# Move of the LN2 transpose output to another PSUM bank, with a new order for the TensorE and ScalarE steps of the pipelined group body

A Trainium2 kernel in raw Bass, reviewed for correctness before it was run.

## The reference

~~~python
import numpy as np
import jax
import jax.numpy as jnp
def _softmax(x, axis=-1):
    return jax.nn.softmax(x, axis=axis)
def _gelu(x):
    return jax.nn.gelu(x, approximate=True)
def _silu(x):
    return jax.nn.silu(x)
def _sigmoid(x):
    return jax.nn.sigmoid(x)
def _layernorm(x, axis=-1, eps=1e-05):
    m = jnp.mean(x, axis=axis, keepdims=True)
    v = jnp.var(x, axis=axis, keepdims=True)
    return (x - m) / jnp.sqrt(v + eps)
def _scatter_add(tgt, idx, src, axis=0):
    return tgt.at[idx].add(src)
def _segment_sum(src, seg, n):
    return jax.ops.segment_sum(src, seg, n)
kernel_name = 'mk_metaformer_d1_conv_nhwc256_r4_6ef7ac'
def setup_inputs(seed: int=0):
    np.random.seed(seed)
    _w = jnp.asarray
    def _rec_inputs():
        import jax
        import jax.numpy as jnp
        _gk = jax.random.key(seed)
        x = -9.26e-05 + 0.9999 * jax.random.normal(jax.random.fold_in(_gk, 1), (4, 48, 48, 64), jnp.float32)
        return x
    x = _rec_inputs()
    def _L0_conv_setup():
        import jax, jax.numpy as jnp
        import numpy as np
        DIM = 64
        HEADS = 8
        HD = DIM // HEADS
        WS = (8, 8)
        DS = (2, 2)
        SH = (4, 4)
        TW = (WS[0] * DS[0], WS[1] * DS[1])
        SCALE = HD ** (-0.5)
        N = WS[0] * WS[1]
        def _rope2(t):
            G, wh, ww, hd = t.shape
            da = hd // 2
            half = da // 2
            inv = 1.0 / 10000.0 ** (jnp.arange(half, dtype=jnp.float32) / half)
            def cs(n):
                ang = jnp.arange(n, dtype=jnp.float32)[:, None] * inv
                return (jnp.cos(ang), jnp.sin(ang))
            cH, sH = cs(wh)
            cW, sW = cs(ww)
            def rot(u, c, s):
                u1, u2 = (u[..., :half], u[..., half:])
                return jnp.concatenate([u1 * c - u2 * s, u1 * s + u2 * c], axis=-1)
            th = rot(t[..., :da], cH[None, :, None, :], sH[None, :, None, :])
            tw = rot(t[..., da:], cW[None, None, :, :], sW[None, None, :, :])
            return jnp.concatenate([th, tw], axis=-1)
        def _build_mask(H, W):
            img = np.zeros((H, W), dtype=np.float32)
            h_sl = (slice(0, -WS[0]), slice(-WS[0], -SH[0]), slice(-SH[0], None))
            w_sl = (slice(0, -WS[1]), slice(-WS[1], 0), slice(0, None))
            cnt = 0
            for hs in h_sl:
                for wsl in w_sl:
                    img[hs, wsl] = cnt
                    cnt += 1
            nH, nW = (H // TW[0], W // TW[1])
            mw = img.reshape(nH, TW[0], nW, TW[1]).transpose(0, 2, 1, 3).reshape(-1, TW[0], TW[1])
            Bm = mw.shape[0]
            mw = mw.reshape(Bm, WS[0], DS[0], WS[1], DS[1]).transpose(0, 1, 3, 2, 4).reshape(Bm, N, DS[0] * DS[1]).transpose(0, 2, 1).reshape(Bm * DS[0] * DS[1], N)
            am = np.where(mw[:, None, :] != mw[:, :, None], -np.inf, 0.0).astype(np.float32)
            return jnp.asarray(am)
        key = jax.random.key(seed)
        k1, k2, k3 = jax.random.split(key, 3)
        x = jax.random.normal(k1, (4, 48, 48, DIM), dtype=jnp.float32)
        W_qkv = jax.random.normal(k2, (DIM, 3 * DIM), dtype=jnp.float32) * 0.02
        b_qkv = jnp.zeros((3 * DIM,), dtype=jnp.float32)
        W_proj = jax.random.normal(k3, (DIM, DIM), dtype=jnp.float32) * 0.02
        b_proj = jnp.zeros((DIM,), dtype=jnp.float32)
        return {'x': x, 'W_qkv': W_qkv, 'b_qkv': b_qkv, 'W_proj': W_proj, 'b_proj': b_proj}
    _L0_conv_all = _L0_conv_setup()
    _L0_conv_in = {k: v for k, v in _L0_conv_all.items() if k in ('W_qkv', 'b_qkv', 'W_proj', 'b_proj')}
    del _L0_conv_all
    def _L0_ffn_setup():
        import jax, jax.numpy as jnp
        import numpy as np
        N_EXPERTS = 8
        TOP_K = 2
        key = jax.random.key(seed)
        ks = jax.random.split(key, 5)
        B, T, C, E, H = (8, 512, 64, 8, 682)
        scale = 1.0 / np.sqrt(C)
        return {'x': jax.random.normal(ks[0], (B, T, C), dtype=jnp.float32), 'router_w': jax.random.normal(ks[1], (E, C), dtype=jnp.float32) * scale, 'w1': jax.random.normal(ks[2], (E, H, C), dtype=jnp.float32) * scale, 'w2': jax.random.normal(ks[3], (E, C, H), dtype=jnp.float32) * (1.0 / np.sqrt(H)), 'w3': jax.random.normal(ks[4], (E, H, C), dtype=jnp.float32) * scale}
    _L0_ffn_all = _L0_ffn_setup()
    _L0_ffn_in = {k: v for k, v in _L0_ffn_all.items() if k in ('router_w', 'w1', 'w2', 'w3')}
    del _L0_ffn_all
    return {'x': x, 'L0_conv_W_qkv': _L0_conv_in['W_qkv'], 'L0_conv_b_qkv': _L0_conv_in['b_qkv'], 'L0_conv_W_proj': _L0_conv_in['W_proj'], 'L0_conv_b_proj': _L0_conv_in['b_proj'], 'L0_ffn_router_w': _L0_ffn_in['router_w'], 'L0_ffn_w1': _L0_ffn_in['w1'], 'L0_ffn_w2': _L0_ffn_in['w2'], 'L0_ffn_w3': _L0_ffn_in['w3']}
def reference(x, L0_conv_W_qkv, L0_conv_b_qkv, L0_conv_W_proj, L0_conv_b_proj, L0_ffn_router_w, L0_ffn_w1, L0_ffn_w2, L0_ffn_w3):
    import jax
    import jax.numpy as jnp
    def _L0_conv_ref(x, W_qkv, b_qkv, W_proj, b_proj):
        import jax, jax.numpy as jnp
        import numpy as np
        DIM = 64
        HEADS = 8
        HD = DIM // HEADS
        WS = (8, 8)
        DS = (2, 2)
        SH = (4, 4)
        TW = (WS[0] * DS[0], WS[1] * DS[1])
        SCALE = HD ** (-0.5)
        N = WS[0] * WS[1]
        def _rope2(t):
            G, wh, ww, hd = t.shape
            da = hd // 2
            half = da // 2
            inv = 1.0 / 10000.0 ** (jnp.arange(half, dtype=jnp.float32) / half)
            def cs(n):
                ang = jnp.arange(n, dtype=jnp.float32)[:, None] * inv
                return (jnp.cos(ang), jnp.sin(ang))
            cH, sH = cs(wh)
            cW, sW = cs(ww)
            def rot(u, c, s):
                u1, u2 = (u[..., :half], u[..., half:])
                return jnp.concatenate([u1 * c - u2 * s, u1 * s + u2 * c], axis=-1)
            th = rot(t[..., :da], cH[None, :, None, :], sH[None, :, None, :])
            tw = rot(t[..., da:], cW[None, None, :, :], sW[None, None, :, :])
            return jnp.concatenate([th, tw], axis=-1)
        def _build_mask(H, W):
            img = np.zeros((H, W), dtype=np.float32)
            h_sl = (slice(0, -WS[0]), slice(-WS[0], -SH[0]), slice(-SH[0], None))
            w_sl = (slice(0, -WS[1]), slice(-WS[1], 0), slice(0, None))
            cnt = 0
            for hs in h_sl:
                for wsl in w_sl:
                    img[hs, wsl] = cnt
                    cnt += 1
            nH, nW = (H // TW[0], W // TW[1])
            mw = img.reshape(nH, TW[0], nW, TW[1]).transpose(0, 2, 1, 3).reshape(-1, TW[0], TW[1])
            Bm = mw.shape[0]
            mw = mw.reshape(Bm, WS[0], DS[0], WS[1], DS[1]).transpose(0, 1, 3, 2, 4).reshape(Bm, N, DS[0] * DS[1]).transpose(0, 2, 1).reshape(Bm * DS[0] * DS[1], N)
            am = np.where(mw[:, None, :] != mw[:, :, None], -np.inf, 0.0).astype(np.float32)
            return jnp.asarray(am)
        Bs, H, W, C = x.shape
        nH, nW = (H // TW[0], W // TW[1])
        nWm = nH * nW * DS[0] * DS[1]
        B_ = Bs * nWm
        Bwin = Bs * nH * nW
        mask = _build_mask(H, W)
        qkv = x.reshape(Bs * H * W, C) @ W_qkv + b_qkv
        qkv = qkv.reshape(B_, N, 3, HEADS, HD).transpose(2, 0, 3, 1, 4)
        q, k, v = (qkv[0], qkv[1], qkv[2])
        q = _rope2(q.reshape(-1, WS[0], WS[1], HD)).reshape(B_, HEADS, N, HD)
        k = _rope2(k.reshape(-1, WS[0], WS[1], HD)).reshape(B_, HEADS, N, HD)
        attn = jnp.einsum('bhnd,bhmd->bhnm', q * SCALE, k)
        attn = attn.reshape(Bs, nWm, HEADS, N, N) + mask[None, :, None, :, :]
        attn = jax.nn.softmax(attn, axis=-1).reshape(B_, HEADS, N, N)
        out = jnp.einsum('bhnm,bhmd->bhnd', attn, v)
        out = out.transpose(0, 2, 1, 3).reshape(B_, N, C)
        out = out.reshape(Bwin, DS[0] * DS[1], N, C).transpose(0, 2, 1, 3)
        out = out.reshape(Bwin, WS[0], WS[1], DS[0], DS[1], C).transpose(0, 1, 3, 2, 4, 5).reshape(Bwin, TW[0], TW[1], C)
        out = out.reshape(Bs, nH, nW, TW[0], TW[1], C).transpose(0, 1, 3, 2, 4, 5).reshape(Bs, H, W, C)
        out = jnp.roll(out, shift=(SH[0], SH[1]), axis=(1, 2))
        out = out.reshape(Bs * H * W, C) @ W_proj + b_proj
        return out.reshape(Bs, H, W, C)
    def _L0_ffn_ref(x, router_w, w1, w2, w3):
        import jax, jax.numpy as jnp
        import numpy as np
        N_EXPERTS = 8
        TOP_K = 2
        B, T, C = x.shape
        flat = x.reshape(-1, C)
        logits = flat @ router_w.T
        probs = jax.nn.softmax(logits, axis=-1)
        topk_probs, topk_idx = jax.lax.top_k(probs, TOP_K)
        topk_probs = topk_probs / (jnp.sum(topk_probs, axis=-1, keepdims=True) + 1e-09)
        onehot = jax.nn.one_hot(topk_idx, N_EXPERTS, dtype=flat.dtype)
        gates = jnp.einsum('nk,nke->ne', topk_probs, onehot)
        h1 = jnp.einsum('nc,ehc->neh', flat, w1)
        h3 = jnp.einsum('nc,ehc->neh', flat, w3)
        h = jax.nn.silu(h1) * h3
        y = jnp.einsum('neh,ech->nec', h, w2)
        out = jnp.einsum('ne,nec->nc', gates, y)
        return out.reshape(B, T, C)
    def _gn(v, G=32, eps=1e-05):
        B_, H_, W_, C_ = v.shape
        g = v.reshape(B_, H_, W_, G, C_ // G)
        m = jnp.mean(g, axis=(1, 2, 4), keepdims=True)
        s = jnp.var(g, axis=(1, 2, 4), keepdims=True)
        return ((g - m) / jnp.sqrt(s + eps)).reshape(v.shape)
    def _ln_c(v, eps=1e-06):
        m = jnp.mean(v, axis=-1, keepdims=True)
        s = jnp.var(v, axis=-1, keepdims=True)
        return (v - m) / jnp.sqrt(s + eps)
    def _ln_t(v, eps=1e-05):
        m = jnp.mean(v, axis=-1, keepdims=True)
        s = jnp.var(v, axis=-1, keepdims=True)
        return (v - m) / jnp.sqrt(s + eps)
    def _to_tokens(v):
        B_, H_, W_, C_ = v.shape
        return v.reshape(B_, H_ * W_, C_)
    def _from_tokens(t, like):
        return t.reshape(like.shape)
    x = x + _L0_conv_ref(_ln_c(x), L0_conv_W_qkv, L0_conv_b_qkv, L0_conv_W_proj, L0_conv_b_proj)
    t = _to_tokens(x)
    t = t + _L0_ffn_ref(_ln_t(t), L0_ffn_router_w, L0_ffn_w1, L0_ffn_w2, L0_ffn_w3)
    x = _from_tokens(t, x)
    return x
_drawn_inputs = setup_inputs
def setup_inputs(seed=0):
    import zlib
    import numpy as np
    out = dict(_drawn_inputs(seed))
    spreads = {'L0_conv_b_qkv': (0.0, 0.1), 'L0_conv_b_proj': (0.0, 0.1)}
    factors = {'L0_conv_W_qkv': 3.032}
    for name, (base, spread) in spreads.items():
        noise = np.random.default_rng([zlib.crc32(name.encode()), seed]).standard_normal(out[name].shape)
        drawn = base * np.exp(spread * noise) if base else spread * noise
        out[name] = jnp.asarray(drawn.astype(out[name].dtype))
    for name, factor in factors.items():
        out[name] = (out[name] * factor).astype(out[name].dtype)
    return out
~~~

## The kernel before

This version passed the check below.

Parts that the change does not touch are left out, as marked.

~~~python
from contextlib import ExitStack
import numpy as np
import concourse.bass as bass
from concourse import mybir
F32 = mybir.dt.float32
BF16 = mybir.dt.bfloat16
U32 = mybir.dt.uint32
U16 = mybir.dt.uint16
I32 = mybir.dt.int32
ALU = mybir.AluOpType
ACT = mybir.ActivationFunctionType
AX = mybir.AxisListType.X
P = 128
BATCH, SIDE, C = 4, 48, 64
HEADS, HD = 8, 8
WIN, DIL, SHIFT = 8, 2, 4
N = WIN * WIN
TOKENS = BATCH * SIDE * SIDE
TILES = TOKENS // P
PER_IMAGE = SIDE * SIDE // N
G = 4
GROUPS = TILES // G
QKV = 3 * C
E, H = 8, 682
FULL = H // P
REST = H - FULL * P
CHUNKS = FULL + 1
assert CHUNKS == 6
WCOLS = CHUNKS * P
RING = 4
HELD = 3
SLOTS = 384
SUB = SLOTS // P
EARLY = (1, 1, 1, 0, 0, 0)
OWN = 3
BEHIND = OWN + 2
SKIP = [EARLY.count(e) * SLOTS for e in range(E)]
REGION = TOKENS + SLOTS + max(SKIP)
MAX_TILES = 2 * TOKENS // SLOTS + E + len(EARLY)
assert EARLY[-1] == 0 and len(EARLY) == OWN + 3
ROW = C + 2
EPS_C, EPS_T = 1e-6, 1e-5
BIG = -1.0e30
THIRD, THIRD_SHIFT = 171, 9
assert SUB == 3 and all(x * THIRD >> THIRD_SHIFT == x // SUB for x in range(TOKENS // P + SUB + 1))
MASKED_PER_IMAGE = PER_IMAGE // 3
MASK_TILE = BATCH * (PER_IMAGE - MASKED_PER_IMAGE) // 2
LAG_SCORE, LAG_MAX, LAG_PT, LAG_PV, LAG_PV2, LAG_PROJ = 4, 4, 5, 5, 6, 8
GT = G * P
FILL_GROUPS = 5
DRAIN_GROUPS = 4
LAST_SENT = 4
FIRST_LAST = GROUPS - LAST_SENT
LAST_UNMASKED = FILL_GROUPS + E - 1
assert (LAST_UNMASKED + 1) * G == MASK_TILE + LAG_SCORE
FIRST_TILES = 5 * G
K_IDENT, K_ROPE, K_SUM, K_HEAD, K_VMASK, K_IOTA, K_BASE, K_SKIP, K_TIL = 0, 128, 256, 384, 388, 390, 398, 406, 414
K_COLS = 422
W_QK, W_V, W_BIAS, W_VBIAS = 0, 128, 192, 194
W_COLS = 195
B_IDENT, B_TRI, B_ONES, B_MASK = 0, 128, 256, 384
B_COLS = 448
def build(nc, x_win, x_res, w_qkv, w_proj, router, w13, w2, kf, kb, tok_id, pad_rows, out):
    ctx = ExitStack()
    with ctx:
        def sb(name, shape, dt=F32):
            return ctx.enter_context(nc.sbuf_tensor(name, shape, dt))
        def sem(name):
            return ctx.enter_context(nc.semaphore(name))
        rows_dram = nc.dram_tensor("expert_rows", (E * REGION, ROW), U32, kind="Internal").ap()
        x_all = sb("x_all", [P, TILES, C])
        res_all = sb("res_all", [P, TILES, C])
        wqkv_sb = sb("wqkv_sb", [P, W_COLS])
        wproj_sb = sb("wproj_sb", [C + 1, C])
        router_sb = sb("router_sb", [P, 2 * E])
        w2_sb = sb("w2_sb", [P, E, CHUNKS, C])
        consts = sb("consts", [P, K_COLS])
        constb = sb("constb", [P, B_COLS], BF16)
        tok_sb = sb("tok_sb", [P, TILES])
        pad_sb = sb("pad_sb", [P, SUB, ROW], U32)
        ident = consts[:, K_IDENT:K_IDENT + P]
# ... lines 82 to 101 left out
        xn = sb("xn", [P, G, 2, C])
        xt = sb("xt", [P, GT])
        q_st = sb("q_st", [P, GT])
        k_st = sb("k_st", [P, GT])
# ... lines 106 to 137 left out
        group_sum = sb("group_sum", [P, E])
        place = sb("place", [P, G, E])
        place2 = sb("place2", [P, G, 2, E])
        slot_f = sb("slot_f", [P, G, 2])
        slot_u = sb("slot_u", [P, 2 + LAST_SENT, G, 2], U32)
        filled = sb("filled", [P, E])
        unused = sb("unused", [P, E])
        late_base = sb("late_base", [P, E])
        cnt_f = sb("cnt_f", [P, E])
        cnt_i = sb("cnt_i", [P, E], I32)
        til_i = sb("til_i", [P, E], I32)
        til_s = sb("til_s", [P, E], I32)
        til_f = sb("til_f", [P, E])
        til_m = sb("til_m", [P, E])
        ends_f = sb("ends_f", [P, E])
        zero8 = sb("zero8", [P, E])
        minus_half = sb("minus_half", [P, G])
        ends_i = sb("ends_i", [P, E], I32)
        ends_mf = sb("ends_mf", [P, E])
        ends_m = sb("ends_m", [P, E], I32)
        padrow_f = sb("padrow_f", [P, E])
        padrow_i = sb("padrow_i", [P, E], I32)
        w13_sb = sb("w13_sb", [P, E, CHUNKS, P])
        xin = sb("xin", [P, SUB, C + ROW], U32)
        meta = sb("meta", [P, MAX_TILES + 1, SUB, 2], U32)
        token = sb("token", [P, SUB], U32)
        xs = sb("xs", [P, SLOTS])
        gate_h = sb("gate_h", [P, RING, SLOTS])
        hid = sb("hid", [P, CHUNKS, SLOTS])
        y_t = sb("y_t", [C, SLOTS])
        spare = sb("spare", [P, E])
        y_odd = sb("y_odd", [C, SLOTS])
        y_out = sb("y_out", [P, SUB, C])
        y_mid = sb("y_mid", [P, SUB - 1, C])
        y_early = sb("y_early", [P, OWN, SUB, C])
        banks = ctx.enter_context(nc.psum_tensor("bank", [P, 8, 512], F32))
        ps = [banks[:, i, :] for i in range(8)]
        ps_proj = ps[0][:, 0:G * C]
        ps_log = ps[1][:, 0:G * E]
        ps_xn2t = ps[6][:, 0:2 * P]
        ps_pos = ps[6][:, 2 * P:2 * P + G * E]
        ps_bias = ps[3][C:C + 1, 0:C]
        ps_pt = ps[4]
        ps_pv = ps[5][:, 0:G * 72]
        ps_q = ps_v = ps[6]
        ps_xt = ps_k = ps_sum = ps[7]
        ps_ot = ps[7][0:C, :]
        ps_filled = ps[6][:, 2 * P + G * E:2 * P + (G + 1) * E]
        ps_cnt = ps[6][:, 2 * P + (G + 1) * E:2 * P + (G + 2) * E]
        ps_h = [ps[2 * r][:, 0:SLOTS] for r in range(RING)]
        ps_g = [ps[2 * r + 1][:, 0:SLOTS] for r in range(RING)]
        rest = banks[:, 2 * (FULL % RING):2 * (FULL % RING) + 2, 0:SLOTS // 2]
        ps_x = ps_h[2]
        ps_y = ps_h[3]
        ps_yt = [ps_g[2][:, c * C:(c + 1) * C] for c in range(SUB)]
        ps_yt_all = ps_g[2][:, 0:SUB * C].rearrange("p (a c) -> p a c", c=C)
        ps_yt_mid = ps_g[2][:, C:SUB * C].rearrange("p (a c) -> p a c", c=C)
        c_in, cb_in = sem("float_consts_in"), sem("other_consts_in")
        x_in, res_in, rest_in = sem("first_x_in"), sem("first_residual_in"), sem("rest_in")
        s_half = sem("minus_half_set")
        s_dummy = sem("dummy_rows_stored")
        w_in, wr_in, we_in = sem("w_qkv_in"), sem("w_proj_and_router_in"), sem("expert_weights_in")
        init_s = sem("init_done")
        s_bias, s_biased = sem("v_bias_projected"), sem("proj_bias_done")
        s1sum, s1mean, s1c, s1sq, s1var, s1vare, s1rstd, s1xn = [sem("ln1_" + n) for n in ("sum", "mean", "c", "sq", "var", "vare", "rstd", "xn")]
        s_xt, s_xtc = sem("xt_ps"), sem("xt_sb")
        s_qk, s_qst, s_kst = sem("q_and_k_ps"), sem("q_rope_done"), sem("k_rope_done")
        s_sum, s_kbd = sem("k_sum_ps"), sem("k_bd_done")
        s_v, s_vbd = sem("v_ps"), sem("v_bd_done")
        s_score, s_max, s_sub, s_exp = sem("score_ps"), sem("max_done"), sem("sub_done"), sem("exp_done")
        s_pt, s_ptc = sem("pt_ps"), sem("pt_sb")
        s_pv, s_rden, s_att = sem("pv_ps"), sem("rden_done"), sem("att_done")
        s_ot, s_otc = sem("ot_ps"), sem("ot_sb")
        s_proj, s_t = sem("proj_ps"), sem("t_done")
        s_tout = sem("t_stored")
        s2sum, s2mean, s2c, s2sq, s2var, s2vare, s2rstd, s2xn = [sem("ln2_" + n) for n in ("sum", "mean", "c", "sq", "var", "vare", "rstd", "xn")]
        s_x2t, s_x2tc, s_log, s_logc = sem("xn2t_ps"), sem("xn2t_sb"), sem("logits_ps"), sem("logits_sb")
        s_max8, s_idx, s_idxf, s_topd, s_tope = sem("max8"), sem("idx8"), sem("idx_f"), sem("top_d"), sem("top_e")
        s_z, s_gden, s_grec, s_gates = sem("z_two"), sem("gate_den"), sem("gate_rec"), sem("gates_done")
        s_chosen, s_members, s_gsum, s_counted, s_tstep = sem("chosen_done"), sem("members_done"), sem("group_sum"), sem("counted_done"), sem("tile_count_step")
        s_pos, s_place, s_place2, s_slotf, s_slotu = sem("pos_ps"), sem("place"), sem("place2"), sem("slot_f"), sem("slot_u")
        s_rows, s_meta = sem("rows_done"), sem("rows_meta")
        s_scat = [sem("rows_scattered_" + n) for n in ("even", "odd")]
# ... lines 221 to 232 left out
        block = ctx.enter_context(nc.Block())
        def groups(eng, body, by_pairs=True):
            def ok(t):
                return not isinstance(t, int) or 0 <= t < TILES
            for g in range(FILL_GROUPS):
                body(g * G, ok, False, g % 2)
            for lo, hi, masked in ((FILL_GROUPS, LAST_UNMASKED + 1, False), (LAST_UNMASKED + 1, GROUPS - 1, True)):
                assert (hi - lo) % 2 == 0
                if by_pairs:
# ... lines 242 to 247 left out
            for g in range(GROUPS - 1, GROUPS + DRAIN_GROUPS):
                body(g * G, ok, True, g % 2)
        def tiles_of(tg):
            if isinstance(tg, int):
                return bass.ds(tg, G)
            return bass.ds(nc.s_assert_within(tg, 0, TILES - G, skip_runtime_bounds_check_because="the loops step through whole groups"), G)
        def after(eng, s, t, back, scale=1):
            v = (t - back + 1) * scale if scale != 1 else t - back + 1
            if not isinstance(v, int):
                eng.wait_ge(s, v)
            elif v > 0:
                eng.wait_ge(s, min(v, TILES * scale))
        def landed(eng, tg, k):
            v = (tg - k * G) * 16 + 2 * G * 16
            if not isinstance(v, int) or v > 0:
                eng.wait_ge(s_scat[k], v)
        def buffer(tg, par):
            g = tg // G if isinstance(tg, int) else -1
            return 2 + g - FIRST_LAST if g >= FIRST_LAST else par
        def hold(eng):
            eng.nop(nofuse=True)
        @block.sync
        def _(sp):
            sp.dma_start(x_all[:, 0:FIRST_TILES, :], x_win[:, 0:FIRST_TILES, :]).then_inc(x_in, 16)
            sp.dma_start(consts[:], kf).then_inc(c_in, 16)
            sp.dma_start(wqkv_sb[:], w_qkv).then_inc(w_in, 16)
            for dst, src in ((constb[:].bitcast(U16), kb), (tok_sb[:], tok_id), (pad_sb[:], pad_rows)):
                sp.dma_start(dst, src).then_inc(cb_in, 16)
# ... lines 276 to 314 left out
            for k in range(2):
                sp.wait_ge(s_scat[k], 16 * TILES)
            start = len(EARLY)
            for e in range(E):
# ... lines 319 to 340 left out
        def _(pe):
# ... lines 342 to 344 left out
            def scores(tg, pair_no, masked):
                after(pe, s_qst, tg, -(G - 1))
                after(pe, s_kbd, tg, -(G - 1))
                after(pe, s_sub, tg + 2 * pair_no + 1, G)
                if pair_no == 0:
                    after(pe, s_t, tg - 2 * G, -(G - 1))
                    after(pe, s_logc, tg - 3 * G, -(G - 1))
                hold(pe)
                if masked:
                    for x in range(2):
                        pe.matmul(ps[2 * pair_no + x], ident_b, mask_b.unsqueeze(1).to_broadcast([P, HEADS, N]), start=True, stop=False)
                for k in range(2):
                    for x in range(2):
                        heads = slice(x * C, (x + 1) * C)
                        for w in range(2):
                            toks = slice((2 * pair_no + k) * P + w * N, (2 * pair_no + k) * P + (w + 1) * N)
                            mm = pe.matmul(ps[2 * pair_no + x][w * N:(w + 1) * N, k * 2 * P:(k + 1) * 2 * P],
                                           q_st[heads, toks], k_bd[heads, :, toks], start=not masked, stop=not masked or k == 1)
                mm.then_inc(s_score, 2)
            def turn_probs(t, jt):
                after(pe, s_ptc, t, 1)
                after(pe, s_exp, t, 0)
# ... lines 367 to 370 left out
            def weigh_values(t, jt):
                after(pe, s_ptc, t, 0)
                after(pe, s_vbd, t - jt, -(G - 1))
                if jt == 0:
                    after(pe, s_att, t - G, -(G - 1))
                hold(pe)
                for pr in range(4):
                    for w in range(2):
                        mm = pe.matmul(ps_pv[w * N:(w + 1) * N, jt * 72 + pr * 18:jt * 72 + (pr + 1) * 18],
                                       pt[:, jt % 2, pr, w * N:(w + 1) * N],
                                       v_bd[:, jt, w, pr, :], start=True, stop=True)
                mm.then_inc(s_pv, 1)
            def turn_rows(n):
# ... lines 384 to 389 left out
            def hidden(n, e, c):
                q = n * CHUNKS + c
                first = isinstance(n, int) and n == 0
                if c == 0:
                    pe.wait_ge(s_xs, n + 1)
                if first and c == 0:
                    pe.wait_ge(s_sub, TILES)
                    pe.wait_ge(s_t, TILES)
                    pe.wait_ge(s_logc, TILES)
                if first and c == 2:
                    pe.wait_ge(s_att, TILES)
                if first and c == 3:
                    pe.wait_ge(s_place, TILES)
                    pe.wait_ge(s_tstep, 1)
                if c < 2 and not first:
                    pe.wait_ge(s_hid, q + HELD - 1)
                if c == 2 and isinstance(n, int) and n < OWN + 2:
                    if n >= 2:
                        pe.wait_ge(s_yearly, n - 1)
# ... lines 409 to 415 left out
                if c < FULL:
                    pe.matmul(ps_h[c % RING], w13_sb[0:C, e, c, :], xs[0:C, :], start=True, stop=True)
                    pe.matmul(ps_g[c % RING], w13_sb[C:2 * C, e, c, :], xs[C:2 * C, :], start=True, stop=True).then_inc(s_h, 1)
                else:
                    half = SLOTS // 2
                    pe.matmul(ps_h[c % RING][:, 0:half], w13_sb[0:C, e, c, :], xs[0:C, 0:half], start=True, stop=True)
                    pe.matmul(ps_g[c % RING][:, 0:half], w13_sb[C:2 * C, e, c, :], xs[C:2 * C, half:], start=True, stop=True).then_inc(s_h, 1)
            def down(n, e, pair_no):
                pe.wait_ge(s_hid, n * CHUNKS + (HELD + max(2 * pair_no + 2, RING)))
# ... lines 425 to 437 left out
            def body(b, ok, masked, par):
                att_g, out_g, route, send = b - G, b - 2 * G, b - 3 * G, b - 4 * G
                if isinstance(b, int) and b == TILES + 3 * G:
                    pe.wait_ge(we_in, 32)
                    pe.wait_ge(s_ptc, TILES)
                    turn_rows(0)
                    for c in range(2):
                        hidden(0, EARLY[0], c)
                if isinstance(b, int) and b == G:
                    pe.wait_ge(wr_in, 32)
                    pe.matmul(ps_bias, wqkv_sb[0:C, W_VBIAS:W_VBIAS + 1], wproj_sb[0:C, :], start=True, stop=True).then_inc(s_bias, 1)
                if isinstance(b, int) and b == LAG_PROJ:
                    pe.wait_ge(cb_in, 48)
                if ok(att_g):
                    scores(att_g, 0, masked)
                if ok(b - LAG_PV2):
                    weigh_values(b - LAG_PV2, 2)
                if ok(b - LAG_PT):
                    turn_probs(b - LAG_PT, 3)
                if ok(b):
                    after(pe, s1xn, b, -(G - 1))
                    after(pe, s_kbd, b - G, -(G - 1))
                    hold(pe)
                    for g in range(G):
                        mm = pe.transpose(ps_xt[:, g * P:(g + 1) * P], xn[:, g, :, :], ident)
                    mm.then_inc(s_xt, G)
                if ok(b - LAG_PV):
                    weigh_values(b - LAG_PV, 3)
                if ok(att_g):
                    if isinstance(b, int) and b == G:
                        pe.wait_ge(s_biased, 1)
                    scores(att_g, 1, masked)
                    turn_probs(att_g, 0)
                if ok(send):
                    after(pe, s_members, send, -(G - 1))
                    pe.wait_ge(s_counted, send + G)
                    after(pe, s_vbd, att_g, -(G - 1))
                    hold(pe)
                    if isinstance(b, int) and b == TILES:
                        pe.matmul(ps_filled, ones_b, counted[:], start=True, stop=True)
                    pe.matmul(ps_pos, tri_b, members[:], start=True, stop=False)
                    for g in range(1, G):
                        pe.matmul(ps_pos[:, g * E:G * E], ones_b, members[:, 0:G - g, :], start=False, stop=False)
                    pe.matmul(ps_pos, ones_b, counted[:].unsqueeze(1).to_broadcast([P, G, E]), start=False, stop=True).then_inc(s_pos, G)
                if ok(out_g):
                    after(pe, s_att, out_g, -(G - 1))
                    after(pe, s_xtc, b, -(G - 1))
                    after(pe, s_kbd, b - G, -(G - 1))
                    hold(pe)
                    for g in range(G):
                        mm = pe.transpose(ps_ot[:, g * P:(g + 1) * P], att[:, g, :], ident)
                    mm.then_inc(s_ot, G)
                if ok(att_g):
                    weigh_values(att_g, 0)
                if ok(route):
                    after(pe, s2xn, route, -(G - 1))
                    after(pe, s_vbd, att_g, -(G - 1))
                    after(pe, s_place, send, -(G - 1))
                    hold(pe)
                    for m in range(2):
                        mm = pe.transpose(ps_xn2t[:, m * P:(m + 1) * P], xn2[:, 2 * m:2 * m + 2, :], ident)
                    mm.then_inc(s_x2t, G)
                if ok(att_g):
                    turn_probs(att_g + 1, 1)
                if ok(b):
                    after(pe, s_xtc, b, -(G - 1))
                    after(pe, s_otc, out_g, -(G - 1))
                    after(pe, s_vbd, b - G, -(G - 1))
                    after(pe, s_x2tc, route, -(G - 1))
                    after(pe, s_place, send, -(G - 1))
                    hold(pe)
                    pe.matmul(ps_q, wqkv_sb[0:C, W_QK:W_QK + P], xt[0:C, :], start=True, stop=True)
                    pe.matmul(ps_k, wqkv_sb[C:2 * C, W_QK:W_QK + P], xt[C:2 * C, :], start=True, stop=True).then_inc(s_qk, G)
                if ok(out_g):
                    after(pe, s_otc, out_g, -(G - 1))
                    after(pe, s_sub, att_g + 1, 0)
                    hold(pe)
                    for g in range(G):
                        mm = pe.matmul(ps_proj[:, g * C:(g + 1) * C], att_t[:, g * P:(g + 1) * P], wproj_sb[:], start=True, stop=True)
                    mm.then_inc(s_proj, G)
                if ok(route):
                    after(pe, s_x2tc, route, -(G - 1))
                    after(pe, s_sub, att_g + 1, 0)
                    hold(pe)
                    for m in range(2):
                        mm = pe.matmul(ps_log[:, m * 2 * E:(m + 1) * 2 * E], xn2_t[:, m, :], router_sb[:], start=True, stop=True)
                    mm.then_inc(s_log, G)
                if ok(b):
                    after(pe, s_kst, b, -(G - 1))
                    hold(pe)
                    pe.matmul(ps_sum, sum_twins, k_st[:], start=True, stop=True).then_inc(s_sum, G)
                if ok(att_g):
                    weigh_values(att_g + 1, 1)
                if ok(att_g):
                    turn_probs(att_g + 2, 2)
                if ok(b):
                    after(pe, s_qst, b, -(G - 1))
                    hold(pe)
                    for w in range(2 * G):
                        for half in range(2):
                            own = slice(half * C, (half + 1) * C)
                            mm = pe.matmul(ps_v[own, w * C:(w + 1) * C], xt[own, w * N:(w + 1) * N], wqkv_sb[own, W_V:W_V + C], start=True, stop=True)
                    mm.then_inc(s_v, G)
            groups(pe, body, by_pairs=False)
            pe.wait_ge(s_counted, TILES + G)
            after(pe, s_place, TILES - 1, 0)
            pe.matmul(ps_cnt, ones_b, counted[:], start=True, stop=True).then_inc(s_cnt, 1)
            def tile(n, e):
                for c in range(2 if isinstance(n, int) and n == 0 else 0, CHUNKS):
                    hidden(n, e, c)
                if isinstance(n, int) and n == 0:
                    pe.wait_ge(s_hid, HELD + 3)
                else:
# ... lines 551 to 565 left out
        def _(act):
            act.wait_ge(c_in, 16)
            act.wait_ge(init_s, 2)
            def normalize1(tg):
# ... lines 570 to 573 left out
                    mm = act.activation(xn[:, g, :, :], ln1_c[:, g, :].unsqueeze(1).to_broadcast([P, 2, C]), ACT.Copy, scale=ln1_rstd[:, g:g + 1])
                mm.then_inc(s1xn, G)
            def normalize2(tg):
                after(act, s2rstd, tg, -(G - 1))
                after(act, s2c, tg, -(G - 1))
                after(act, s_x2t, tg, 1)
                after(act, s_rows, tg, 1)
                for g in range(G):
                    mm = act.activation(xn2[:, g, :], ln2_c[:, g, :], ACT.Copy, scale=ln2_rstd[:, g:g + 1])
                mm.then_inc(s2xn, G)
            def keep_turned(t, jt):
                after(act, s_pt, t, 0)
                after(act, s_pv, t, 2)
                act.activation(pt[:, jt % 2, :, :], ps_pt[:, :], ACT.Copy).then_inc(s_ptc, 1)
            def exponent(t, jt):
                after(act, s_sub, t, 0)
                act.activation(probs[:, jt % 2, :, :], probs[:, jt % 2, :, :], ACT.Exp).then_inc(s_exp, 1)
            def copy_rows(n):
                act.wait_ge(s_x2, n + 1)
                act.activation(xs[:], ps_x, ACT.Copy).then_inc(s_xs, 1)
            normalize1(0)
            def body(b, ok, masked, par):
                att_g, out_g, route, send = b - G, b - 2 * G, b - 3 * G, b - 4 * G
                if ok(b - LAG_PT):
                    keep_turned(b - LAG_PT, 3)
                if ok(b):
                    after(act, s_xt, b, -(G - 1))
                    after(act, s_v, b - G, -(G - 1))
                    act.activation(xt[:], ps_xt, ACT.Copy).then_inc(s_xtc, G)
                if ok(att_g):
                    exponent(att_g, 0)
                    after(act, s_v, att_g, -(G - 1))
                    after(act, s_pv, att_g - G, -(G - 1))
                    v = ps_v.rearrange("p (x d) -> p x d", d=2 * HD)
                    for h in range(2):
                        mm = act.activation(v_bd[:, :, :, :, h * HD:(h + 1) * HD].rearrange("p g w a d -> p (g w a) d"),
                                            v[:, :, h * HD:(h + 1) * HD], ACT.Copy, scale=v_mask[:, h:h + 1])
                    mm.then_inc(s_vbd, G)
                    keep_turned(att_g, 0)
                if ok(route):
                    normalize2(route)
                if ok(att_g):
                    exponent(att_g + 1, 1)
                if ok(out_g):
                    after(act, s_ot, out_g, -(G - 1))
                    after(act, s_proj, out_g, 1)
                    act.activation(att_t[0:C, :], ps_ot, ACT.Copy).then_inc(s_otc, G)
                if ok(route):
                    after(act, s_x2t, route, -(G - 1))
                    act.activation(xn2_t[:].rearrange("p a d -> p (a d)"), ps_xn2t, ACT.Copy).then_inc(s_x2tc, G)
                if ok(att_g):
                    keep_turned(att_g + 1, 1)
                if ok(route):
                    after(act, s_log, route, -(G - 1))
                    after(act, s_idx, route, 1)
                    act.activation(logits[:].rearrange("p a d -> p (a d)"), ps_log, ACT.Copy).then_inc(s_logc, G)
                    if isinstance(b, int) and b == TILES + 2 * G:
                        copy_rows(0)
                if ok(att_g):
                    exponent(att_g + 2, 2)
                if ok(b):
                    after(act, s_sum, b, -(G - 1))
                    after(act, s_score, b - G, -(G - 1))
                    for k in range(4):
                        mm = act.activation(k_bd[:, k, :], ps_sum, ACT.Copy, scale=head_mask[:, k:k + 1])
                    mm.then_inc(s_kbd, G)
                if ok(att_g):
                    keep_turned(att_g + 2, 2)
                if ok(att_g):
                    exponent(att_g + 3, 3)
                if ok(b + G):
                    normalize1(b + G)
                if ok(route):
                    after(act, s2xn, route, -(G - 1))
                    to = buffer(route, 1 - par)
                    if to < 2:
                        landed(act, route - 2 * G, to)
                    for k in range(2):
                        mm = act.activation(rows[:, to, :, k, 0:C].bitcast(F32), xn2[:], ACT.Copy)
                    mm.then_inc(s_rows, G)
                    after(act, s_topd, route, -(G - 1))
                    after(act, s_z, route, 1)
                    after(act, s_gates, route, 1)
                    act.activation(top_e[:], top_d[:], ACT.Exp).then_inc(s_tope, G)
            groups(act, body)
            act.activation(spare[:], ident[:, 0:E], ACT.Silu)
            def tile(n):
                for c in range(CHUNKS):
                    act.wait_ge(s_h, n * CHUNKS + (c + 1))
                    hold(act)
                    if c < FULL:
                        mm = act.activation(gate_h[:, c % RING, :], ps_h[c % RING], ACT.Silu)
                    else:
                        mm = act.activation(gate_h[0:C, c % RING, :].rearrange("p (a t) -> p a t", a=2), rest[0:C], ACT.Silu)
                    mm.then_inc(s_silu, 1)
                copy_rows(n + 1)
                if not isinstance(n, int) or n > 0:
                    act.wait_ge(s_ytsb, n)
                act.wait_ge(s_yc, (n + 1) * (CHUNKS // 2))
# ... lines 673 to 684 left out
        def _(dve):
# ... lines 686 to 766 left out
            def place_rows(tg):
                after(dve, s_pos, tg, -(G - 1))
                dve.wait_ge(s_counted, tg + G)
                after(dve, s_gsum, tg, -(G - 1))
                base = late_base[:] if isinstance(tg, int) and tg >= FIRST_LAST * G else region_base
                dve.tensor_tensor(place[:].rearrange("p g e -> p (g e)"), ps_pos, base.unsqueeze(1).to_broadcast([P, G, E]), ALU.add).then_inc(s_place, G)
                dve.tensor_tensor(counted[:], counted[:], group_sum[:], ALU.add).then_inc(s_counted, G)
            def keep_chosen(tg):
                after(dve, s_place, tg, -(G - 1))
                dve.tensor_tensor(place2[:], chosen[:], place[:].unsqueeze(2).to_broadcast([P, G, 2, E]), ALU.mult).then_inc(s_place2, G)
            def slots(tg):
# ... lines 778 to 802 left out
            def soften(t, jt):
# ... lines 804 to 810 left out
                dve.tensor_tensor(probs[:, jt % 2, :, :].rearrange("p (x h) k -> p x h k", x=2), sc,
                                  top_s.unsqueeze(3).to_broadcast([P, 2, HEADS // 2, N]), ALU.subtract).then_inc(s_sub, 1)
            def rotate(tg, src, dst, which, table, s_done, s_read, last_read):
                after(dve, s_qk, tg, -(G - 1))
                after(dve, s_read, last_read, -(G - 1))
                dve.scalar_tensor_tensor(out=dst[:].rearrange("p (w n) -> p w n", n=N), in0=src.rearrange("p (w n) -> p w n", n=N),
                                         scalar=wqkv_sb[:, W_BIAS + which:W_BIAS + which + 1],
                                         in1=table.unsqueeze(1).to_broadcast([P, 2 * G, N]), op0=ALU.add, op1=ALU.mult).then_inc(s_done, G)
            dve.wait_ge(x_in, 16)
# ... lines 820 to 831 left out
            def body(b, ok, masked, par):
                new, att_g, out_g, route, send = b + G, b - G, b - 2 * G, b - 3 * G, b - 4 * G
                if isinstance(b, int) and b == FIRST_TILES - 2 * G:
                    dve.wait_ge(rest_in, 32)
                if isinstance(b, int) and b == LAG_PROJ:
                    dve.wait_ge(res_in, 16)
                if isinstance(b, int) and b == G:
                    dve.wait_ge(s_bias, 1)
                    dve.tensor_tensor(wproj_sb[C:C + 1, :], ps_bias, wproj_sb[C:C + 1, :], ALU.add).then_inc(s_biased, 1)
# ... lines 841 to 857 left out
                if ok(att_g):
                    soften(att_g + 1, 1)
                if ok(send):
                    if isinstance(b, int) and b == TILES:
                        find_late_base()
                    place_rows(send)
                    gate_sums(send)
                    keep_chosen(send)
                    gate_divisor(send)
                    slots(send)
                    gate_reciprocal(send)
                if ok(new):
                    ln1_center_squares(new)
                if ok(send):
                    gate_values(send)
                    if isinstance(b, int) and b >= TILES:
                        fill_last(send)
                if ok(att_g):
                    soften(att_g + 2, 2)
                if ok(b):
                    rotate(b, ps_k, k_st, 1, rope_k, s_kst, s_sum, b - G)
                if ok(new):
                    ln1_squares(new)
# ... lines 881 to 887 left out
                if ok(b):
                    rotate(b, ps_q, q_st, 0, rope_q, s_qst, s_score, b - G)
                if ok(out_g):
                    ln2_average(out_g)
# ... lines 892 to 946 left out
            def meta_slot(m, back):
                if isinstance(m, int):
                    return bass.ds(m + BEHIND - back, 1)
                return bass.ds(nc.s_assert_within(m + (BEHIND - back), 0, MAX_TILES, skip_runtime_bounds_check_because="one slot for each tile"), 1)
# ... lines 951 to 955 left out
            def send_mid(m, c):
                slot = meta_slot(m, 2)
                dve.wait_ge(s_mid, m + 1)
                if not isinstance(m, int) or m > 0:
                    dve.wait_ge(s_added[c], m * 16)
                hold(dve)
# ... lines 962 to 970 left out
            def tail(m):
# ... lines 972 to 978 left out
                dve.tensor_tensor(y_mid[:], ps_yt_mid, gates_of.to_broadcast([P, SUB - 1, C]), ALU.mult).then_inc(s_mid, 1)
                if not isinstance(m, int) or m > -1:
                    dve.wait_ge(s_added[0], m * 16 + 16)
                hold(dve)
# ... lines 983 to 989 left out
            def tile(m):
                for c in range(CHUNKS):
# ... lines 992 to 998 left out
                    mm.then_inc(s_hid, 1)
                    if c in (1, 3) and (not isinstance(m, int) or m >= 0):
                        send_mid(m, 1 + c // 2)
                keep_meta(m + 1)
                if not isinstance(m, int) or m > OWN - BEHIND:
                    tail(m)
                elif m > -BEHIND:
# ... lines 1006 to 1023 left out
        def _(pool):
# ... lines 1025 to 1039 left out
            def softened(tg, j):
                after(pool, s_sub, tg + j, 0)
                hold(pool)
            def pause(tg, k, n):
# ... lines 1044 to 1060 left out
            def body(b, ok, masked, par):
                if isinstance(b, int) and b == FIRST_TILES - 2 * G:
                    pool.wait_ge(rest_in, 32)
                if isinstance(b, int) and b == 4 * G:
                    pool.wait_ge(cb_in, 48)
                    pool.wait_ge(s_prepad, 16 * sum(SKIP) // SLOTS)
                new, att_g, out_g, route, send, sent = b + G, b - G, b - 2 * G, b - 3 * G, b - 4 * G, b - 5 * G
                drain = isinstance(b, int) and b >= TILES
                if ok(route) and not (drain and b > TILES):
                    root(ln2_rstd, ln2_vare, s2vare, s2rstd, s2xn, route)
                if ok(sent) and not (drain and b > TILES):
                    softened(att_g, 0)
                    scatter(1 - par, (6,), 1 - par)
                if ok(new):
                    center(new)
                if ok(sent) and not (drain and b > TILES):
                    scatter(1 - par, (7,), 1 - par)
                if ok(send) and drain:
                    to = buffer(send, par)
                    after(pool, s_slotu, send, -(G - 1))
# ... lines 1081 to 1194 left out
def kernel(x, L0_conv_W_qkv, L0_conv_b_qkv, L0_conv_W_proj, L0_conv_b_proj, L0_ffn_router_w, L0_ffn_w1, L0_ffn_w2, L0_ffn_w3):
# ... lines 1196 to 1230 left out
    args = {n: nc.dram_tensor(n, a.shape, mybir.dt.from_np(a.dtype), kind="ExternalInput").ap() for n, a in arrays.items()}
    out = nc.dram_tensor("out", (TOKENS + SLOTS, C), F32, kind="ExternalOutput").ap()
# ... lines 1233 to 1239 left out
~~~

## The change

The transposed LN2 rows (`ps_xn2t`) leave bank 6, where they stood between the routing positions and the q projection, and take the upper half of bank 0 beside `ps_proj`. The q/k projection then no longer has to wait for `s_x2tc`, so TensorE can issue it right after the first `weigh_values` and VectorE can start the rotations sooner. ScalarE's steps are put in the matching order: the `att_t` copy comes first, then the exponent, `normalize2`, the turned probabilities and the router steps.

~~~diff
--- before.py
+++ after.py
@@ -173,9 +173,9 @@
         banks = ctx.enter_context(nc.psum_tensor("bank", [P, 8, 512], F32))
         ps = [banks[:, i, :] for i in range(8)]
         ps_proj = ps[0][:, 0:G * C]
         ps_log = ps[1][:, 0:G * E]
-        ps_xn2t = ps[6][:, 0:2 * P]
+        ps_xn2t = ps[0][:, G * C:G * C + 2 * P]
         ps_pos = ps[6][:, 2 * P:2 * P + G * E]
         ps_bias = ps[3][C:C + 1, 0:C]
         ps_pt = ps[4]
         ps_pv = ps[5][:, 0:G * 72]
@@ -488,27 +488,25 @@
                         mm = pe.transpose(ps_ot[:, g * P:(g + 1) * P], att[:, g, :], ident)
                     mm.then_inc(s_ot, G)
                 if ok(att_g):
                     weigh_values(att_g, 0)
+                if ok(b):
+                    after(pe, s_xtc, b, -(G - 1))
+                    after(pe, s_otc, out_g, -(G - 1))
+                    after(pe, s_vbd, b - G, -(G - 1))
+                    after(pe, s_place, send, -(G - 1))
+                    hold(pe)
+                    pe.matmul(ps_q, wqkv_sb[0:C, W_QK:W_QK + P], xt[0:C, :], start=True, stop=True)
+                    pe.matmul(ps_k, wqkv_sb[C:2 * C, W_QK:W_QK + P], xt[C:2 * C, :], start=True, stop=True).then_inc(s_qk, G)
+                if ok(att_g):
+                    turn_probs(att_g + 1, 1)
                 if ok(route):
                     after(pe, s2xn, route, -(G - 1))
-                    after(pe, s_vbd, att_g, -(G - 1))
-                    after(pe, s_place, send, -(G - 1))
+                    after(pe, s_sub, att_g + 1, 0)
                     hold(pe)
                     for m in range(2):
                         mm = pe.transpose(ps_xn2t[:, m * P:(m + 1) * P], xn2[:, 2 * m:2 * m + 2, :], ident)
                     mm.then_inc(s_x2t, G)
-                if ok(att_g):
-                    turn_probs(att_g + 1, 1)
-                if ok(b):
-                    after(pe, s_xtc, b, -(G - 1))
-                    after(pe, s_otc, out_g, -(G - 1))
-                    after(pe, s_vbd, b - G, -(G - 1))
-                    after(pe, s_x2tc, route, -(G - 1))
-                    after(pe, s_place, send, -(G - 1))
-                    hold(pe)
-                    pe.matmul(ps_q, wqkv_sb[0:C, W_QK:W_QK + P], xt[0:C, :], start=True, stop=True)
-                    pe.matmul(ps_k, wqkv_sb[C:2 * C, W_QK:W_QK + P], xt[C:2 * C, :], start=True, stop=True).then_inc(s_qk, G)
                 if ok(out_g):
                     after(pe, s_otc, out_g, -(G - 1))
                     after(pe, s_sub, att_g + 1, 0)
                     hold(pe)
@@ -609,29 +607,27 @@
                         mm = act.activation(v_bd[:, :, :, :, h * HD:(h + 1) * HD].rearrange("p g w a d -> p (g w a) d"),
                                             v[:, :, h * HD:(h + 1) * HD], ACT.Copy, scale=v_mask[:, h:h + 1])
                     mm.then_inc(s_vbd, G)
                     keep_turned(att_g, 0)
-                if ok(route):
-                    normalize2(route)
-                if ok(att_g):
-                    exponent(att_g + 1, 1)
                 if ok(out_g):
                     after(act, s_ot, out_g, -(G - 1))
                     after(act, s_proj, out_g, 1)
                     act.activation(att_t[0:C, :], ps_ot, ACT.Copy).then_inc(s_otc, G)
+                if ok(att_g):
+                    exponent(att_g + 1, 1)
+                if ok(route):
+                    normalize2(route)
+                if ok(att_g):
+                    keep_turned(att_g + 1, 1)
                 if ok(route):
                     after(act, s_x2t, route, -(G - 1))
                     act.activation(xn2_t[:].rearrange("p a d -> p (a d)"), ps_xn2t, ACT.Copy).then_inc(s_x2tc, G)
                 if ok(att_g):
-                    keep_turned(att_g + 1, 1)
+                    exponent(att_g + 2, 2)
                 if ok(route):
                     after(act, s_log, route, -(G - 1))
                     after(act, s_idx, route, 1)
                     act.activation(logits[:].rearrange("p a d -> p (a d)"), ps_log, ACT.Copy).then_inc(s_logc, G)
-                    if isinstance(b, int) and b == TILES + 2 * G:
-                        copy_rows(0)
-                if ok(att_g):
-                    exponent(att_g + 2, 2)
                 if ok(b):
                     after(act, s_sum, b, -(G - 1))
                     after(act, s_score, b - G, -(G - 1))
                     for k in range(4):
~~~

## The check

The check is the build for the chip, then a run in the instruction-level simulator with its race detector on. The run must end, and the outputs must be finite and agree with the reference within bounds. The ways it can end:

A. it passes
B. a data race: two accesses to the same memory (SBUF, PSUM or DRAM) that nothing orders, a PSUM bank conflict among them
C. a semaphore race: a wait that different increments can meet, or an increment or clear that is not ordered with a wait and can change what the wait sees
D. deadlock or hang: instructions wait on each other for ever, whether the build finds the cycle, the simulator stops, or the run times out
E. NaN or inf turns up in an output or on the way
F. wrong values: finite, but they differ from the reference by more than the check allows
G. a read of memory that was never written or still holds another tile's data, or an access out of bounds
H. the build refuses the kernel: no space, an operand or instruction that the hardware rules do not allow, or a check of the builder such as low-precision accumulation
I. the chip stops the program with an error

## The review, before the run

**Least trusted: bank 0 after the move.** `ps_proj` is `ps[0][:, 0:256]` and `ps_xn2t` is now `ps[0][:, 256:512]`. The bytes are disjoint, but both cover all 128 partitions of one 2 KiB bank.

The new TensorE order is: transposes into `ps_xn2t`, `then_inc(s_x2t, G)`, then four `ps_proj` matmuls, then the router matmul. The projection waits only for `s_otc` of `out_g` and `s_sub` of `att_g + 1`.

ScalarE reads `ps_xn2t` after `s_x2t` and signals `s_x2tc`. The first TensorE wait on `s_x2tc` is before `ps_log`, after the projection.
- `s_otc` comes from an ScalarE copy that precedes the `xn2_t` copy, so it orders nothing here.
- `s_sub` comes from VectorE's `soften`, which does not depend on that copy.
- So TensorE's writes of bank 0 and ScalarE's read of bank 0 are unordered, in the same bank and the same quadrants.

The times also overlap. After `normalize2`, ScalarE runs `keep_turned(att_g + 1, 1)` over 512 columns, about 0.6 µs. TensorE meanwhile does two transposes and then four projections, so the `xn2_t` copy starts about when the projections run.

VectorE's read of `ps_proj` after `s_proj` is likewise unordered against ScalarE's read of `ps_xn2t`. The Trainium skill's PSUM page says two engines on one bank and quadrant collide even at disjoint columns, reads against reads included.

The old code respected this. Its transposes waited on `s_place` although `ps_pos` had other columns of bank 6, and `ps_q` waited on `s_x2tc`. The first trip with both `route` and `out_g` is b = 3G, in the unrolled fill.

**Second fault, later: `copy_rows(0)` is gone.** The old ScalarE body called it at `b == TILES + 2 * G`. The new body does not, and no other hunk adds it.
- At `b == TILES + 3 * G` TensorE runs `turn_rows(0)` and then `hidden(0, EARLY[0], 0)`, which does `pe.wait_ge(s_xs, n + 1)`, i.e. 1.
- `s_xs` is raised only in `copy_rows`. The remaining visible call is `copy_rows(n + 1)` in ScalarE's `tile`, after `act.wait_ge(s_h, n * CHUNKS + (c + 1))`.
- `s_h` needs `hidden(0, ..., 0)`. TensorE waits for `s_xs` = 1 and ScalarE for `s_h` = 1, for ever.

This is a certain hang if the run gets that far. It lies in the last drain group, after every loop trip has met the bank 0 conflict.

**Checked and found safe**
- Transposes over old scores in bank 0: `after(pe, s_sub, att_g + 1, 0)` covers both tiles of pair 0.
- Transposes over the previous trip's `ps_proj`: `s2xn` of `route` (b - 3G) follows from `s_t` of that group by data, in the drain too.
- Next trip's pair 0 scores: `after(pe, s_logc, tg - 3 * G, ...)` names this `route`, and ScalarE's logits copy follows its `xn2_t` copy.
- q/k projection without `s_x2tc`: bank 6 now holds only `ps_pos`, q and v here, covered by `s_place` and `s_vbd`. Bank 7 is covered by `s_xtc` and `s_otc`.
- Earlier q/k wait on `s_otc`: ScalarE's `att_t` copy needs only `s_ot` and the previous `s_proj`, both issued earlier, so no cycle.
- `exponent(att_g + 2, 2)` before the logits copy: in the visible VectorE body nothing between `soften(att_g + 1, 1)` and `soften(att_g + 2, 2)` uses the current `route`.
- `normalize2` after `exponent(att_g + 1, 1)`: TensorE's transposes now follow `turn_probs(att_g + 1, 1)`, matching ScalarE's order.
- Shape: 256 + 256 = 512 fp32 columns fit one bank. `start=True` of the projections clears written-bits, not the transposed data.

The doubt is whether the detector works by bank or by byte. By byte, the hang is the first failure.

A 1%, B 56%, C 1%, D 39%, E 0.5%, F 1%, G 0.5%, H 0.5%, I 0.5%.

Forecast: B

## The result

The version failed with a data race.

~~~text
PsumBankConflict: PSUM bank conflict (core 0): Activation READ(bank) and the earlier PE WRITE(bank) both use PSUM bank 0, partitions 0-31, and nothing orders them: the earlier instruction is PE instruction #254 and engine Activation is only synchronized with PE instructions through #250. Two engines may not access one 2048-byte PSUM bank within the same 32-partition quadrant at the same time, reads included and whether or not their bytes overlap (here partitions 0-127 on PE and 0-127 on Activation): the bank is one single-ported RAM per partition and the hardware does not arbitrate. On trn2 the NEFF runs to completion and NRT reports TRAINIUM_NC_ERROR_TYPE_PSUM_COLLISION (NRT_EXEC_COMPLETED_WITH_ERR, code 1004), a colliding read can return corrupted data and a colliding Activation or DVE write is mostly dropped; measured for every pairing of a PE write, an Activation read or write and a DVE read or write in one block, clean across quadrants and across banks. Order the two with a semaphore wait, or put them on different banks. (neuron-cc's scheduler fences such pairs, in a pass concourse does not run; Tile serializes the accesses to each PSUM bank.)
Prior Instruction I-958 :  PE Matmult out=[dt.float32@bank_set+192:[[4096, 128], [1, 64]]] in=[dt.float32@wproj_sb_set:[[64, 65], [1, 64]], dt.float32@att_t_set+384:[[512, 65], [1, 128]]] start_tensor_calc=True stop_tensor_calc=True tile_size=(128, 128) tile_position=(0, 0)  update:S[proj_ps]+=4
Current Instruction I-3085 : ACT Activation out=[dt.float32@xn2_t_set:[[256, 128], [1, 256]]] in=[dt.float32@bank_set+256:[[4096, 128], [1, 256]], 0, 1, 0] func=ActivationFunctionType.Copy  update:S[xn2t_sb]+=4
~~~

## The repair

A later version passed the same check. Against the failing version:

~~~diff
--- before.py
+++ after.py
@@ -168,19 +168,19 @@
         spare = sb("spare", [P, E])
         y_odd = sb("y_odd", [C, SLOTS])
         y_out = sb("y_out", [P, SUB, C])
         y_mid = sb("y_mid", [P, SUB - 1, C])
         y_early = sb("y_early", [P, OWN, SUB, C])
         banks = ctx.enter_context(nc.psum_tensor("bank", [P, 8, 512], F32))
         ps = [banks[:, i, :] for i in range(8)]
         ps_proj = ps[0][:, 0:G * C]
         ps_log = ps[1][:, 0:G * E]
-        ps_xn2t = ps[0][:, G * C:G * C + 2 * P]
+        ps_xn2t = ps[1][:, 2 * P:4 * P]
         ps_pos = ps[6][:, 2 * P:2 * P + G * E]
         ps_bias = ps[3][C:C + 1, 0:C]
         ps_pt = ps[4]
         ps_pv = ps[5][:, 0:G * 72]
         ps_q = ps_v = ps[6]
         ps_xt = ps_k = ps_sum = ps[7]
         ps_ot = ps[7][0:C, :]
         ps_filled = ps[6][:, 2 * P + G * E:2 * P + (G + 1) * E]
         ps_cnt = ps[6][:, 2 * P + (G + 1) * E:2 * P + (G + 2) * E]
@@ -621,18 +621,20 @@
                 if ok(route):
                     after(act, s_x2t, route, -(G - 1))
                     act.activation(xn2_t[:].rearrange("p a d -> p (a d)"), ps_xn2t, ACT.Copy).then_inc(s_x2tc, G)
                 if ok(att_g):
                     exponent(att_g + 2, 2)
                 if ok(route):
                     after(act, s_log, route, -(G - 1))
                     after(act, s_idx, route, 1)
                     act.activation(logits[:].rearrange("p a d -> p (a d)"), ps_log, ACT.Copy).then_inc(s_logc, G)
+                    if isinstance(b, int) and b == TILES + 2 * G:
+                        copy_rows(0)
                 if ok(b):
                     after(act, s_sum, b, -(G - 1))
                     after(act, s_score, b - G, -(G - 1))
                     for k in range(4):
                         mm = act.activation(k_bd[:, k, :], ps_sum, ACT.Copy, scale=head_mask[:, k:k + 1])
                     mm.then_inc(s_kbd, G)
                 if ok(att_g):
                     keep_turned(att_g + 2, 2)
                 if ok(att_g):
~~~

## Which parts matter

Each of these was run through the same check:

- only the part of the repair at lines 177 to 177 (from `ps_xn2t = ps[0][:, G * C:G * C + 2 * P]`) of the failing version: deadlocked ("DeadlockException: Deadlock detected! / simulate(): machine quiescent with 5 timeline(s) still parked — deadlock: /   core 0 I-162: parked on SemWait { wait: SyncWait { sync_type: semaphore, id: 198, ant_name: Some("meta_kept"), wait_mode: sem_ge_imm, wait_value: Some(1), wait_reg: None }, receive_overhead_ns: 0 }")
- only the part of the repair at lines 630 to 630 (from `if ok(b):`) of the failing version: failed with a data race, as before

## Why

**The race.** The change put `ps_xn2t = ps[0][:, G * C:G * C + 2 * P]` beside `ps_proj = ps[0][:, 0:G * C]`. Columns 0-255 and 256-511 do not overlap, but they are one bank on all 128 partitions.

TensorE now issues two transposes into `ps_xn2t` (`then_inc(s_x2t, G)`), then four projections into `ps_proj`. The projections wait only for `s_otc` and `s_sub`. TensorE's first wait for `s_x2tc` after the transposes comes after the projections, before `ps_log`. ScalarE's copy out of `ps_xn2t` waits only for `s_x2t`. So the projection writes and that read are unordered.

The message fits. The earlier write is `bank_set+192` from `wproj_sb`, the fourth projection. The later read is `bank_set+256` into `xn2_t`. ScalarE is synchronized through TensorE #250, and the write is #254, four further on.

The count also fits the trip, leaving out waits and holds and taking four instructions per `turn_probs` (its lines are left out):
- b = 0 issues 23, b = 4 issues 68, and b = 8 issues 95, together 186.
- b = 12 issues 62 before the transposes, which are then #249 and #250.
- The projections are #251 to #254.

That is b = 3G, the first trip with both `route` and `out_g`.

Before the change, the q/k step stood between transposes and projections and held `after(pe, s_x2tc, route, -(G - 1))`. In trips with `ok(b)`, as here, it therefore kept the projections behind the copy as well; the drain trips have no q/k step. The change moved the buffer into the projections' bank and removed that order together.

**What cures the race.** The repair sets `ps_xn2t = ps[1][:, 2 * P:4 * P]`, in the bank of `ps_log`. There the order is a chain:
- The transposes wait for `s_sub` of `att_g + 1`, so pair 0's scores have been read.
- ScalarE's copy waits for `s_x2t`.
- The router matmul waits for `s_x2tc`.
- ScalarE's logits copy waits for `s_log`.
- The next pair 0 scores wait for `s_logc`.

No two engines touch bank 1 unordered in the visible lines, so this is a real cure. It also parts ScalarE's read from VectorE's read of `ps_proj`, a second pair for which the visible lines show no order; no message reports it, and the VectorE lines that read `ps_proj` are left out.

**The second fault.** The change also dropped `copy_rows(0)` at `b == TILES + 2 * G`. With only the bank line repaired, the run deadlocks; with only `copy_rows(0)` restored, the race stays. Both parts are needed.

In code order, TensorE's waiter is at the start of the body at `b == TILES + 3 * G`: `hidden(0, EARLY[0], 0)` does `pe.wait_ge(s_xs, n + 1)`. After it stand its `s_h` increment and that trip's `ps_pos` matmuls. ScalarE, in `tile` after all groups, first meets `act.wait_ge(s_h, n * CHUNKS + (c + 1))`; its remaining visible `s_xs` increment, in `copy_rows(n + 1)`, stands behind that. So TensorE waits for `s_xs` = 1 from ScalarE, and ScalarE waits for `s_h` = 1 from TensorE.

The printed line names a wait on `meta_kept` instead. VectorE's `place_rows` of that trip needs the `ps_pos` matmuls, and its visible `keep_meta` call comes later, so that wait looks like a consequence. Only one of the five parked timelines is printed, so the path is inferred.

**Not faults by themselves.** The new places of the q/k projection, the `att_t` copy, `normalize2` and the exponents stay in the passing version. Keeping bank 0 and waiting for `s_x2tc` before the projection might also cure the race: not run.

## On a chip

Yes, where the two accesses fall at the same time, which no run on a chip tested: the Trainium skill's PSUM page says a TensorE write and a ScalarE read on one bank and quadrant collide even at disjoint columns, with error 1004 and mostly wrong data in the read. By the code, the missing `copy_rows(0)` would also leave the engines waiting on a chip; that rests on the semaphores and the simulator's partial run.

## The review in hindsight

The review named the right cause and the right letter. The deciding step was listing TensorE's waits between the transposes and the projections and finding that "The first TensorE wait on `s_x2tc` is before `ps_log`, after the projection", then judging by bank and quadrant, not by columns. The message shows exactly that pair.

The trip it gave, b = 3G, agrees with the instruction count, if `turn_probs` issues four instructions. It also found the missing `copy_rows(0)`, which the partial repair confirms as a deadlock, and put it rightly after the race. Its open doubt, whether the detector works by bank or by byte, is settled by the message: "whether or not their bytes overlap".

The runs show no flaw in it; its claim that the times overlap and its VectorE pair were not tested. It could have added that the removed `s_x2tc` wait had also stood ahead of the projections in TensorE's old order, so in this trip the deletion and the bank move together opened the race.

## What to carry to other kernels

When a PSUM buffer moves to another bank, list every engine's access to that whole bank and check that a semaphore orders each pair of accesses from different engines to the same quadrant; free columns are not enough. When a wait is removed because its own instruction no longer needs it, check which later instructions on that engine relied on standing behind it. When a block is reordered, compare the calls before and after: a dropped one-time call that raises a semaphore can hang a much later wait, hidden until the first fault is cured.
